# A change to a kernel

A Trainium2 kernel in raw Bass. Each change is traced through the code before it is run; then its result is given, and at the end why.

## The inputs

From the reference program:

~~~python
kernel_name = 'mk_xattn_ffn_d1_seqx_r2_228e2e'
~~~

The reference program's inputs, by name, type and shape:

~~~text
x: float32 [8, 1024, 1024]
ctx_2048: float32 [8, 64, 1024]
mask_BxS2_bk0: bool [8, 64]
L0_ffn_weight: float32 [1024, 1024]
L0_ffn_lora_A: float32 [8, 16, 1024]
L0_ffn_lora_B: float32 [8, 1024, 16]
L0_ffn_router_w: float32 [8, 1024]
~~~

## The kernel

This version passes the check below. Parts that the changes do not touch are left out, as marked.

~~~python
import concourse.bass as bass
from concourse import mybir
from contextlib import ExitStack
def xattn_lora_moe_kernel(
    nc: bass.Bass,
    x_in: bass.AP,
    xT_in: bass.AP,
    ctx_in: bass.AP,
    ctxT_in: bass.AP,
    wT_in: bass.AP,
    bT_in: bass.AP,
    out: bass.AP,
):
    f32 = mybir.dt.float32
    f32r = mybir.dt.float32r
    u8 = mybir.dt.uint8
    u32 = mybir.dt.uint32
    ALU = mybir.AluOpType
    ACT = mybir.ActivationFunctionType
    AX = mybir.AxisListType
    P = 128
    NT, _, D = x_in.shape
    NB, _, _, M = ctxT_in.shape
    ER, O = bT_in.shape
    WC = wT_in.shape[2]
    LR = WC - O
    E = LR - ER
    R = ER // E
    C = D // P
    HC = C // 2
    H = 512
    TPB = NT // NB
    CW = ctx_in.shape[2]
    T2 = 2 * P
    XS = 8
    XF = 4
    XA = 5
    Q = 4
    QP = P // Q
    DQ = D // Q
    EQ = E // Q
    TS = 2
    QS = Q // TS
    EPS = 1e-5
    SCALING = 2.0
    SCALE = float(D) ** -0.5
    MASKED = 1e30
    assert D == 2 * H and O == 2 * H and M * 2 == P and ER == P and TPB % XS == 0
    SIDE = WC // 6 * 2
    W0 = O - 2 * SIDE
    GROUPS = [(0, W0 + LR), (W0 + LR, SIDE), (W0 + LR + SIDE, SIDE)]
    OUTS = [(0, W0), (W0, SIDE), (W0 + SIDE, SIDE)]
    G = len(GROUPS)
    WPARTS = 4
    CP = C // WPARTS
    LAST = (NB - 1, TPB - 1)
    def count(tile, per, more=0):
        b, j = tile
        return b * (TPB * per) + (j * per + more)
    def after(tile, n):
        return (tile[0], tile[1] + n)
    def exists(tile):
        return not isinstance(tile[0], int) or tile[0] * TPB + tile[1] < NT
    def slot(tile):
        return tile[1] % XS
    def pairs(tile, per, more=0):
        b, j = tile
        return b * (TPB // 2 * per) + (j // 2 * per + more)
    stack = ExitStack()
    with stack:
        def sb(name, shape, dt=f32):
            return stack.enter_context(nc.sbuf_tensor(name, shape, dt))
        def ps(name, shape):
            return stack.enter_context(nc.psum_tensor(name, shape, f32))
        def sem(name):
            return stack.enter_context(nc.semaphore(name))
        w_hi = sb("w_hi", [P, C, WC], f32r)
        w_lo = sb("w_lo", [P, C, WC], f32r)
        b_hi = sb("b_hi", [P, O], f32r)
        b_lo = sb("b_lo", [P, O], f32r)
        w_raw = [sb(f"w_raw{i}", [P, C, GROUPS[0][1]]) for i in range(2)]
        b_raw = w_raw[1][:, 0:3, :].rearrange("p c n -> p (c n)")[:, 0:O]
        ctxT = sb("ctxT", [P, C, 2 * M], f32r)
        ctx_hi = sb("ctx_hi", [P, D], f32r)
        ctx_lo = sb("ctx_lo", [P, D], f32r)
        ctx_raw = sb("ctx_raw", [P, CW])
        mask_raw = ctx_raw[:, D:CW].bitcast(u8)
        ctxT_raw = sb("ctxT_raw", [P, C, M])
        ctxT_centred = sb("ctxT_centred", [P, C, M])
        ctx_sum = sb("ctx_sum", [P, M])
        mask_f = sb("mask_f", [P, M])
        mask_bias = sb("mask_bias", [P, M])
        any_valid = sb("any_valid", [P, 1])
        x_first = sb("x_first", [P, XF, D])
        xn = sb("xn", [P, D])
        xq = sb("xq", [P, Q, DQ])
        xT_raw = sb("xT_raw", [P, 2, 2, C, P])
        xT_hi = sb("xT_hi", [P, 2, C, P], f32r)
        xT_lo = sb("xT_lo", [P, 2, C, P], f32r)
        sT = sb("sT", [P, T2])
        x2T = sb("x2T", [P, C, P])
# ... lines 102 to 117 left out
        rstd2 = sb("rstd2", [P, 1])
        neg_mean2 = sb("neg_mean2", [P, 1])
        shift2 = sb("shift2", [P, 1])
        s_part = sb("s_part", [P, M])
        s_all = sb("s_all", [P, M])
        neg_max = sb("neg_max", [P, 1])
        e_all = sb("e_all", [P, M])
        e_split = sb("e_split", [P, 2 * M], f32r)
        e_sum = sb("e_sum", [P, 1])
        e_inv = sb("e_inv", [P, 1])
        e_scale = sb("e_scale", [P, 1])
        eT = sb("eT", [P, P], f32r)
        top8 = sb("top8", [P, 8])
        top8_at = sb("top8_at", [P, 8], u32)
        top2_at = sb("top2_at", [P, 2])
        gate_num = sb("gate_num", [P, 1])
        gate_den = sb("gate_den", [P, 1])
        gate_inv = sb("gate_inv", [P, 1])
        gate_b = sb("gate_b", [P, E])
        w_dense = sb("w_dense", [P, E])
        h = sb("h", [P, ER])
        hT_hi = sb("hT_hi", [P, P], f32r)
        hT_lo = sb("hT_lo", [P, P], f32r)
        x_rest = [w_raw[0], w_raw[1], w_raw[1], w_raw[1]]
        x_from = [0, 0, D, 2 * D]
        hq = w_raw[0][:, C - 1, 0:P]
        eq = w_raw[0][:, C - 1, P:2 * P]
        e_raw = w_raw[0][:, C - 1, 2 * P:3 * P]
        sq = w_raw[0][:, C - 2, 0:T2]
        s_raw = w_raw[0][:, C - 3, 0:T2].rearrange("p (i k c) -> p i k c", i=Q, k=2)
        base_ps = [[ps(f"base_ps{g}_{k}", [P, H]) for k in range(2 if g == 0 else 1)] for g in range(G)]
        s_ps = ps("s_ps", [P, H])
        h_ps = ps("h_ps", [P, H])
        ro_ps = ps("ro_ps", [P, D])
        st_ps = ro_ps[:, 0:2 * M]
        et_ps = ro_ps[:, H:H + P]
        def x(tile):
            i = slot(tile) - XF
            if i < 0:
                return x_first[:, slot(tile), :]
            return x_rest[i][:, :, :].rearrange("p c n -> p (c n)")[:, x_from[i]:x_from[i] + D]
        def base_bank(tile, g):
            return base_ps[g][tile[1] % len(base_ps[g])]
        def lr_ps(tile):
            return base_bank(tile, 0)[:, W0:W0 + LR]
        def first_x2T(tile, i):
            if tile == (0, 0):
                return base_bank(tile, 1 + i)[:, :]
            return base_bank(tile, 0)[:, :] if i == 0 else h_ps[:, :]
        def first_e(i):
            return e_split[:, :].rearrange("p (r j) -> p j r", j=Q)[:, 2 * i:2 * i + 2, :]
        def by_blocks(t):
            return t.rearrange("p (j r) -> p j r", r=QP)
        def half(t, i):
            return t[:, i * H:(i + 1) * H]
        def chunks(t, i):
            return t[:, i * HC:(i + 1) * HC, :].rearrange("p c n -> p (c n)")
        def w_columns(t, g):
            c0, n = GROUPS[g]
            return t[:, :, c0:c0 + n]
        def w_part(t, g, r):
            return w_columns(t, g)[:, r * CP:(r + 1) * CP, :]
        def raw_part(g, r):
            return w_raw[g % 2][:, r * CP:(r + 1) * CP, 0:GROUPS[g][1]]
        x_loaded = [sem(f"x_loaded{s}") for s in range(XS)]
        stored = [sem(f"stored{s}") for s in range(XS)]
# ... lines 184 to 189 left out
        ctx_rest_loaded = sem("ctx_rest_loaded")
        first_ctx_half = sem("first_ctx_half")
        first_xT_half = sem("first_xT_half")
        w_loaded = [[sem(f"w_loaded{g}_{r}") for r in range(WPARTS)] for g in range(G)]
        b_loaded = sem("b_loaded")
        CONSTANTS = E + 4
# ... lines 196 to 204 left out
        ctx_mean_done = sem("ctx_mean_done")
        ctx_centred = sem("ctx_centred")
        ctxT_hi_done = sem("ctxT_hi_done")
        ctxT_split = sem("ctxT_split")
        ctx_hi_done = sem("ctx_hi_done")
        ctx_split = sem("ctx_split")
        mask_step = sem("mask_step")
        ln1_step = sem("ln1_step")
# ... lines 213 to 223 left out
        softmax_step = sem("softmax_step")
        exp_done = sem("exp_done")
        e_split_done = sem("e_split_done")
        eT_done = sem("eT_done")
        eT_copied = sem("eT_copied")
        readout_done = sem("readout_done")
        x1_done = sem("x1_done")
# ... lines 231 to 254 left out
        FREE = 2 * G
        out_done = sem("out_done")
        block = stack.enter_context(nc.Block())
        def w_low(engine, g, r):
            engine.wait_ge(w_hi_done[g], r + 1)
            engine.tensor_tensor(w_part(w_lo, g, r), raw_part(g, r), w_part(w_hi, g, r).bitcast(f32),
                                 ALU.subtract).then_inc(w_split[g][r], 1)
        def first_ctx_low(engine, i, done):
            engine.wait_ge(ctx_hi_done, 1)
            engine.tensor_tensor(half(ctx_lo, i), half(ctx_raw, i), half(ctx_hi, i).bitcast(f32),
                                 ALU.subtract).then_inc(done, 1)
        def ctx_low(engine, b):
            engine.wait_ge(ctx_hi_done, b + 1)
            engine.tensor_tensor(ctx_lo[:, :], ctx_raw[:, 0:D], ctx_hi[:, :].bitcast(f32),
                                 ALU.subtract).then_inc(ctx_split, 1)
        @block.sync
        def _(sp):
            def load_x(tile):
                b, j = tile
                sp.dma_start(x(tile), x_in[b * TPB + j]).then_inc(x_loaded[slot(tile)], 16)
            def load_xT(tile):
                b, j = tile
                k = j // 2 % 2
                for i in range(2):
                    sp.dma_start(xT_raw[:, k, i], xT_in[b * TPB + (j + i)]).then_inc(xT_loaded[k][i], 16)
            def load_ctx(b):
                sp.dma_start(ctx_raw[:, :], ctx_in[b]).then_inc(ctx_loaded, 16)
            def load_w(g, r):
                sp.dma_start(raw_part(g, r), w_part(wT_in, g, r)).then_inc(w_loaded[g][r], 16)
            def load_ctxT(b):
                sp.dma_start(ctxT_raw[:, :, :], ctxT_in[b]).then_inc(ctxT_loaded, 16)
            def store(tile):
                b, j = tile
                sp.wait_ge(out_done, count(tile, G, FREE + G))
                sp.dma_start(out[b * TPB + j], x(tile)).then_inc(stored[slot(tile)], 16)
            def exchange(tile):
                sp.wait_ge(xn_done, count(tile, 1, 1))
                for a in range(Q):
                    sp.dma_start(xq[a * QP:(a + 1) * QP, :, :],
                                 xn[:, a * DQ:(a + 1) * DQ]).then_inc(xq_loaded, 16)
            sp.dma_start(ctxT_raw[:, 0:HC, :], ctxT_in[0][:, 0:HC, :]).then_inc(ctxT_loaded, 16)
            sp.dma_start(xT_raw[:, 0, 0, 0:HC, :], xT_in[0][:, 0:HC, :]).then_inc(xT_loaded[0][0], 16)
            sp.dma_start(x((0, 0))[:, 0:H], x_in[0][:, 0:H]).then_inc(x_loaded[0], 16)
# ... lines 298 to 316 left out
            def h_exchange(tile):
                sp.wait_ge(hq_done, count(tile, 1, 1 - 2))
                for i in range(Q):
                    sp.dma_start(h[:, i * QP:(i + 1) * QP], hq[i * QP:(i + 1) * QP, :]).then_inc(h_loaded, 16)
            def e_exchange(tile):
                sp.wait_ge(eq_done, count(tile, 1, 1 - 4))
                for i in range(Q):
                    sp.dma_start(e_raw[:, i * QP:(i + 1) * QP], eq[i * QP:(i + 1) * QP, :]).then_inc(e_loaded, 16)
            def s_exchange(tile):
                sp.wait_ge(sq_done, pairs(tile, 1, 1 - 2))
                for i in range(Q):
                    sp.dma_start(s_raw[:, i].rearrange("p k c -> p (k c)"),
                                 sq[i * QP:(i + 1) * QP, :]).then_inc(s_loaded, 16)
            def step(tile, first=False):
                b, j = tile
                if exists(after(tile, 2)) and not first:
                    exchange(after(tile, 2))
                if exists(after(tile, 3)) and not first:
                    e_exchange(after(tile, 3))
                store(tile)
                if exists(after(tile, 1)) and not first:
                    h_exchange(after(tile, 1))
                if exists(after(tile, XA)):
                    bx, jx = after(tile, XA)
                    if not isinstance(b, int) or b > 0 or jx >= XS:
                        sp.wait_ge(stored[jx % XS], b * (16 * TPB // XS) + 16 * (jx // XS))
                    elif jx == XF + 1:
                        sp.wait_ge(b_split, 1)
                    load_x(after(tile, XA))
                if first:
                    sp.wait_ge(xT_split, pairs((0, 2), 2, 2))
                    load_xT((0, 6))
                if j % 2 == 0 and exists(after(tile, 4)):
                    s_exchange(after(tile, 4))
                if j % 2 == 1 and exists(after(tile, 7)):
                    sp.wait_ge(xT_split, pairs(after(tile, 3), 2, 2))
                    load_xT(after(tile, 7))
                if j == 1 and exists((b, TPB)):
                    sp.wait_ge(ctx_split, b + 1)
                    sp.wait_ge(mask_step, b * 3 + 3)
                    load_ctx(b + 1)
                    sp.wait_ge(ctx_centred, b + 1)
                    load_ctxT(b + 1)
            for j in range(TPB):
                step((0, j), first=(j == 0))
            with sp.Fori(1, NB - 1) as b:
                for j in range(TPB):
                    step((b, j))
            for j in range(TPB - 1):
                step((NB - 1, j))
            for g in range(G):
                o0, n = OUTS[g]
                sp.wait_ge(out_done, count(LAST, G, FREE + g + 1))
                sp.dma_start(out[NT - 1][:, o0:o0 + n], x(LAST)[:, o0:o0 + n]).then_inc(stored[slot(LAST)], 16)
            for s in range(XS):
                sp.wait_ge(stored[s], 16 * NT // XS + (16 * (G - 1) if s == slot(LAST) else 0))
        @block.gpsimd
        def _(pool):
            pool.memset(one_dth[:, :], 1.0 / D).then_inc(constants_ready, 1)
            pool.memset(ident[:, :], 0.0).then_inc(ident_zeroed, 1)
            pool.wait_ge(ident_zeroed, 1)
            pool.affine_select(out=ident[:, :], in_=ident[:, :], compare_op=ALU.not_equal, fill=1.0,
                               base=0, pattern=[[-1, P]], channel_multiplier=1).then_inc(constants_ready, 1)
            pool.memset(neg_half[:, :], -0.5).then_inc(constants_ready, 1)
            pool.memset(eps_sum[:, :], EPS * D).then_inc(constants_ready, 1)
            for e in range(E):
                pool.memset(iota8[:, e:e + 1], float(e)).then_inc(constants_ready, 1)
            pool.wait_ge(constants_ready, CONSTANTS)
            def norm1(tile):
                pool.wait_ge(ln1_step, count(tile, 2, 2))
                pool.tensor_tensor(var_eps1[:, :], sum_sq1[:, :], eps_sum[:, :], ALU.add).then_inc(var_eps1_done, 1)
                pool.wait_ge(var_eps1_done, count(tile, 1, 1))
                pool.tensor_tensor(rstd1[:, :], var_eps1[:, :], neg_half[:, :], ALU.pow).then_inc(rstd1_done, 1)
            def norm2(tile):
                pool.wait_ge(ln2_step, count(tile, 4, 4))
                pool.tensor_tensor(rstd2[:, :], var_eps2[:, :], neg_half[:, :], ALU.pow).then_inc(rstd2_done, 1)
                pool.wait_ge(neg_mean2_done, count(tile, 1, 1))
                pool.wait_ge(rstd2_done, count(tile, 1, 1))
                pool.tensor_tensor(shift2[:, :], neg_mean2[:, :], rstd2[:, :], ALU.mult).then_inc(shift2_done, 1)
            def step(tile):
                if exists(after(tile, 3)):
                    norm1(after(tile, 3))
                if exists(after(tile, 2)):
                    norm2(after(tile, 2))
            norm1((0, 0))
            first_ctx_low(pool, 0, first_ctx_half)
            pool.wait_ge(xT_split, 2)
            w_low(pool, 0, 0)
            norm2((0, 0))
            norm1((0, 1))
            pool.wait_ge(x2T_hi_done, 1)
            w_low(pool, 0, 3)
            pool.wait_ge(w_split[1][3], 1)
            w_low(pool, 1, 2)
            norm2((0, 1))
            pool.wait_ge(h_done, 1)
            w_low(pool, 2, 0)
            norm1((0, 2))
            norm1((0, 3))
            norm2((0, 2))
            norm1((0, 4))
            norm2((0, 3))
            for j in range(2, TPB):
                step((0, j))
            with pool.Fori(1, NB - 1) as b:
                for j in range(TPB):
                    step((b, j))
            for j in range(TPB):
                step((NB - 1, j))
        @block.scalar
        def _(act):
            def ctxT_high(b):
                act.wait_ge(ctx_centred, b + 1)
                act.copy(ctxT[:, :, 0:M], ctxT_centred[:, :, :]).then_inc(ctxT_hi_done, 1)
            def ctx_high(b):
                act.wait_ge(ctx_loaded, b * 16 + 16)
                if isinstance(b, int) and b == 0:
                    act.wait_ge(ctx_rest_loaded, 16)
                act.wait_ge(readout_done, count((b, 0), 2))
                act.copy(ctx_hi[:, :], ctx_raw[:, 0:D]).then_inc(ctx_hi_done, 1)
            def norm1_mean(tile):
                b, j = tile
                xs = x(tile)
                junk = x2T[:, :, :].rearrange("p c n -> p (c n)")
                act.wait_ge(x_loaded[slot(tile)], b * (16 * TPB // XS) + 16 * (j // XS + 1))
                if isinstance(b, int) and tile == (0, 0):
# ... lines 443 to 447 left out
            def norm1_squares(tile):
                xs = x(tile)
                junk = x2T[:, :, :].rearrange("p c n -> p (c n)")
                act.wait_ge(ln1_step, count(tile, 2, 1))
                act.activation(junk, xs, ACT.Square, bias=neg_mean1[:, :], accum_out=sum_sq1[:, :]).then_inc(ln1_step, 1)
            def xT_high(tile, i):
                b, j = tile
                k = j // 2 % 2
                act.wait_ge(xT_loaded[k][i], b * (16 * TPB // 4) + 16 * (j // 4 + 1))
                if isinstance(b, int) and tile == (0, 0):
                    act.wait_ge(xT_rest_loaded[i], 16)
                act.wait_ge(sT_done, pairs(tile, 1))
                act.copy(xT_hi[:, i], xT_raw[:, k, i]).then_inc(xT_hi_done, 1)
            def sT_copy(tile):
                act.wait_ge(sT_done, pairs(tile, 1, 1))
                act.wait_ge(scores_done, count(tile, 1))
                act.copy(sT[:, :], s_ps[:, 0:T2]).then_inc(sT_copied, 1)
            def softmax_exp(tile):
                act.wait_ge(softmax_step, count(tile, 5, 3))
                act.wait_ge(eq_done, count(tile, 1, -4))
                act.activation(e_all[:, :], s_all[:, :], ACT.Exp, bias=neg_max[:, :],
                               accum_out=e_sum[:, :]).then_inc(exp_done, 1)
                act.activation(e_split[:, 0:M], s_all[:, :], ACT.Exp, bias=neg_max[:, :]).then_inc(exp_done, 1)
            def eT_copy(tile):
                act.wait_ge(e_loaded, count(tile, 16 * Q, 16 * Q * (1 - 4)))
                act.wait_ge(readout_done, count(tile, 2))
                act.copy(eT[:, :], e_raw).then_inc(eT_copied, 1)
            def first_softmax_exp(tile):
                act.wait_ge(softmax_step, count(tile, 5, 3))
                act.wait_ge(e_split_done, count(tile, 1))
                act.wait_ge(x1_done, count(tile, 2))
                act.wait_ge(eT_done, count(tile, 1))
                act.activation(e_all[:, :], s_all[:, :], ACT.Exp, bias=neg_max[:, :],
                               accum_out=e_sum[:, :]).then_inc(exp_done, 1)
                act.activation(first_e(0), by_blocks(s_all[:, :]), ACT.Exp, bias=neg_max[:, :]).then_inc(exp_done, 1)
            def first_eT_copy(tile):
                act.wait_ge(eT_done, count(tile, 1, 1))
                act.wait_ge(readout_done, count(tile, 2))
                act.copy(eT[:, :], et_ps).then_inc(eT_copied, 1)
            def norm2(tile):
                act.wait_ge(shift2_done, count(tile, 1, 1))
                act.wait_ge(x2T_done, count(tile, TS))
                act.activation(xn[:, :], x(tile), ACT.Identity, bias=shift2[:, :],
                               scale=rstd2[:, :]).then_inc(xn_done, 1)
            def x2T_high(tile):
                act.wait_ge(x2T_done, count(tile, TS, TS))
                for i in range(2):
                    act.copy(chunks(xT2_hi[:, tile[1] % 2], i), chunks(x2T, i)).then_inc(x2T_hi_done, 1)
            def gate_exp(tile):
                act.wait_ge(router_step, count(tile, 7, 1))
                act.activation(gate_num[:, :], top8[:, 0:1], ACT.Exp, bias=top8[:, 1:2],
                               scale=-1.0).then_inc(gate_exp_done, 1)
            def hT_high(tile):
                act.wait_ge(h_loaded, count(tile, 16 * Q, 16 * Q * (1 - 2)))
                act.wait_ge(base_done, count(tile, G))
                act.copy(hT_hi[:, :], h[:, :]).then_inc(hT_hi_done, 1)
            def first_hT_high(tile):
                act.wait_ge(hT_done, count(tile, 1, 1))
                act.copy(hT_hi[:, :], h_ps[:, 0:P]).then_inc(hT_hi_done, 1)
            def first_sT_copy():
                act.wait_ge(first_sT_done, 1)
                act.copy(sT[:, 0:P], s_ps[:, 0:P]).then_inc(first_sT_copied, 1)
            def second_sT_copy():
                act.wait_ge(sT_done, 1)
                act.copy(sT[:, P:T2], s_ps[:, P:T2]).then_inc(sT_copied, 1)
            def first_norm2(tile):
                act.wait_ge(shift2_done, count(tile, 1, 1))
                act.wait_ge(x2T_done, count(tile, TS))
                for i, done in enumerate([first_xn_half, xn_done]):
                    act.activation(half(xn, i).rearrange("p (c a n) -> p a c n", a=Q, n=QP),
                                   x(tile).rearrange("p (a c n) -> p a c n", a=Q, n=QP)[:, :, i * HC:(i + 1) * HC],
                                   ACT.Identity, bias=shift2[:, :], scale=rstd2[:, :]).then_inc(done, 1)
            def first_x2T_high(tile):
                for i in range(2):
                    act.wait_ge(x2T_done, count(tile, TS, i + 1))
                    act.copy(chunks(xT2_hi[:, tile[1] % 2], i), first_x2T(tile, i)).then_inc(x2T_hi_done, 1)
            def b_high():
                act.wait_ge(b_loaded, 16)
                act.copy(b_hi[:, :], b_raw).then_inc(b_hi_done, 1)
            def w_high(g, r):
                act.wait_ge(w_loaded[g][r], 16)
                act.copy(w_part(w_hi, g, r), raw_part(g, r)).then_inc(w_hi_done[g], 1)
            def step(tile):
                b, j = tile
                nxt, nxt2 = after(tile, 1), after(tile, 2)
                if exists(nxt2):
                    softmax_exp(nxt2)
                if exists(after(tile, 3)):
                    norm1_mean(after(tile, 3))
                    norm1_squares(after(tile, 3))
                gate_exp(tile)
                if j == TPB - 4 and exists((b, TPB)):
                    ctxT_high(b + 1)
                if exists(nxt2):
                    eT_copy(nxt2)
                if exists(nxt):
                    x2T_high(nxt)
                hT_high(tile)
                if j == TPB - 3 and exists((b, TPB)):
                    ctx_high(b + 1)
                if j % 2 == 1 and exists(after(tile, 5)):
                    for i in range(2):
                        xT_high(after(tile, 5), i)
                if exists(nxt2):
                    norm2(nxt2)
            act.dma_start(ctxT_raw[:, HC:C, :], ctxT_in[0][:, HC:C, :]).then_inc(ctxT_rest_loaded, 16)
            act.dma_start(xT_raw[:, 0, 0, HC:C, :], xT_in[0][:, HC:C, :]).then_inc(xT_rest_loaded[0], 16)
            act.dma_start(x((0, 0))[:, H:D], x_in[0][:, H:D]).then_inc(x_rest_loaded[0], 16)
# ... lines 556 to 558 left out
            act.wait_ge(constants_ready, CONSTANTS)
            act.copy(gate_num[:, :], neg_half[:, :]).then_inc(tables_loaded, 1)
            xT_high((0, 0), 0)
            ctxT_high(0)
# ... lines 563 to 620 left out
        def _(dve):
            def mask(b):
                if b == 0:
                    dve.wait_ge(ctx_rest_loaded, 16)
                else:
                    dve.wait_ge(ctx_loaded, b * 16 + 16)
                dve.tensor_copy(mask_f[:, :], mask_raw).then_inc(mask_step, 1)
                dve.wait_ge(mask_step, b * 3 + 1)
                dve.tensor_scalar(mask_bias[:, :], mask_f[:, :], -1.0, MASKED, ALU.add, ALU.mult)\
                   .then_inc(mask_step, 1)
                dve.reduce_max(any_valid[:, :], mask_f[:, :], AX.X).then_inc(mask_step, 1)
            def ctx_sum_chunks(b):
                dve.wait_ge(ctxT_loaded, b * 16 + 16)
                if b == 0:
                    dve.wait_ge(ctxT_rest_loaded, 16)
                dve.tensor_reduce(out=ctx_sum[:, :], in_=ctxT_raw[:, :, :].rearrange("p c m -> p m c"), axis=AX.X,
                                  op=ALU.add).then_inc(ctx_sum_done, 1)
            def ctx_centre(b):
                dve.wait_ge(ctx_mean_done, b + 1)
                dve.tensor_tensor(ctxT_centred[:, :, :], ctxT_raw[:, :, :],
                                  h_ps[:, P:P + M].unsqueeze(1).to_broadcast([P, C, M]),
                                  ALU.subtract).then_inc(ctx_centred, 1)
            def ctxT_low(b):
                dve.wait_ge(ctxT_hi_done, b + 1)
                dve.tensor_tensor(ctxT[:, :, M:2 * M], ctxT_centred[:, :, :], ctxT[:, :, 0:M].bitcast(f32),
                                  ALU.subtract).then_inc(ctxT_split, 1)
            def first_norm1_stats():
                for i, loaded in enumerate([x_loaded[1], x_rest_loaded[1]]):
                    dve.wait_ge(loaded, 16)
                    dve.bn_stats(first_stats1[:, 6 * i:6 * i + 6], half(x((0, 1)), i)).then_inc(first_ln1_step, 1)
                dve.wait_ge(first_ln1_step, 2)
                dve.sem_inc(waits_alone, 1)
                dve.bn_aggr(first_mean_var1[:, :], first_stats1[:, :]).then_inc(first_ln1_step, 1)
                dve.wait_ge(first_ln1_step, 3)
                dve.wait_ge(var_eps1_done, 1)
                dve.tensor_scalar(sum_sq1[:, :], first_mean_var1[:, 1:2], float(D), None, ALU.mult).then_inc(ln1_step, 2)
            def first_x2T_low(tile):
                for i in range(2):
                    dve.wait_ge(x2T_hi_done, count(tile, 2, i + 1))
                    dve.tensor_tensor(chunks(xT2_lo[:, tile[1] % 2], i), first_x2T(tile, i),
                                      chunks(xT2_hi[:, tile[1] % 2], i).bitcast(f32), ALU.subtract).then_inc(x2T_split, 1)
            def b_low():
                dve.wait_ge(b_hi_done, 1)
                dve.tensor_tensor(b_lo[:, :], b_raw, b_hi[:, :].bitcast(f32), ALU.subtract).then_inc(b_split, 1)
            def xT_low(tile, i):
                dve.wait_ge(xT_hi_done, pairs(tile, 2, i + 1))
                dve.tensor_tensor(xT_lo[:, i], xT_raw[:, tile[1] // 2 % 2, i], xT_hi[:, i].bitcast(f32),
                                  ALU.subtract).then_inc(xT_split, 1)
            def first_xT_low(t, i):
                if t == 0:
                    dve.wait_ge(xT_hi_done, 1)
                else:
                    dve.wait_ge(xT_hi_done, 2)
                dve.tensor_tensor(chunks(xT_lo[:, t], i), chunks(xT_raw[:, 0, t], i),
                                  chunks(xT_hi[:, t], i).bitcast(f32), ALU.subtract)\
                   .then_inc(first_xT_half if i == 0 else xT_split, 1)
            def softmax_scores(tile):
                b, j = tile
# ... lines 679 to 682 left out
                dve.wait_ge(s_loaded, pairs(tile, 16 * Q, 16 * Q * (1 - 2)))
                dve.scalar_tensor_tensor(out=by_blocks(s_part[:, :]), in0=s_raw[:, 2:4, k, :], scalar=rstd1[:, :],
                                         in1=by_blocks(mask_bias[:, :]), op0=ALU.mult, op1=ALU.add)\
                   .then_inc(softmax_step, 1)
                dve.wait_ge(softmax_step, count(tile, 5, 1))
                dve.scalar_tensor_tensor(out=by_blocks(s_all[:, :]), in0=s_raw[:, 0:2, k, :], scalar=rstd1[:, :],
                                         in1=by_blocks(s_part[:, :]), op0=ALU.mult, op1=ALU.add)\
                   .then_inc(softmax_step, 1)
                dve.wait_ge(softmax_step, count(tile, 5, 2))
                dve.tensor_reduce(out=neg_max[:, :], in_=s_all[:, :], axis=AX.X, op=ALU.max,
                                  negate=True).then_inc(softmax_step, 1)
            def first_softmax_scores(tile):
                if tile == (0, 0):
                    dve.wait_ge(mask_step, 3)
                dve.wait_ge(rstd1_done, count(tile, 1, 1))
                dve.wait_ge(scores_done, count(tile, 1, 1))
                dve.scalar_tensor_tensor(out=s_part[:, :], in0=st_ps[:, M:2 * M], scalar=rstd1[:, :],
                                         in1=mask_bias[:, :], op0=ALU.mult, op1=ALU.add).then_inc(softmax_step, 1)
                dve.wait_ge(softmax_step, count(tile, 5, 1))
                dve.scalar_tensor_tensor(out=s_all[:, :], in0=st_ps[:, 0:M], scalar=rstd1[:, :],
                                         in1=s_part[:, :], op0=ALU.mult, op1=ALU.add).then_inc(softmax_step, 1)
                dve.wait_ge(softmax_step, count(tile, 5, 2))
                dve.tensor_reduce(out=neg_max[:, :], in_=s_all[:, :], axis=AX.X, op=ALU.max,
                                  negate=True).then_inc(softmax_step, 1)
            def softmax_split(tile):
                dve.wait_ge(exp_done, count(tile, 2, 2))
                dve.tensor_tensor(e_split[:, M:2 * M], e_all[:, :], e_split[:, 0:M].bitcast(f32),
                                  ALU.subtract).then_inc(e_split_done, 1)
                softmax_sum(tile)
            def e_transposes(tile):
                dve.wait_ge(e_split_done, count(tile, 1, 1))
                dve.transpose(eq, e_split[:, :].bitcast(f32)).then_inc(eq_done, 1)
            def s_transposes(tile):
                dve.wait_ge(sT_done, pairs(tile, 1, 1))
                dve.transpose(sq.rearrange("p (j k c) -> p k j c", k=2, c=QP),
                              s_ps[:, 0:T2].rearrange("p (k j c) -> p k j c", k=2, c=QP)).then_inc(sq_done, 1)
            def first_softmax_split(tile):
                dve.wait_ge(exp_done, count(tile, 2, 2))
                dve.tensor_tensor(first_e(1), by_blocks(e_all[:, :]), first_e(0).bitcast(f32),
                                  ALU.subtract).then_inc(e_split_done, 1)
                softmax_sum(tile)
            def softmax_sum(tile):
                dve.reciprocal(e_inv[:, :], e_sum[:, :]).then_inc(softmax_step, 1)
                dve.wait_ge(softmax_step, count(tile, 5, 4))
                dve.tensor_tensor(e_scale[:, :], e_inv[:, :], any_valid[:, :], ALU.mult).then_inc(softmax_step, 1)
            def add_readout(tile):
                dve.wait_ge(softmax_step, count(tile, 5, 5))
                for i in range(2):
                    xh = half(x(tile), i)
                    dve.wait_ge(readout_done, count(tile, 2, i + 1))
                    dve.scalar_tensor_tensor(out=xh, in0=half(ro_ps, i), scalar=e_scale[:, :], in1=xh,
                                             op0=ALU.mult, op1=ALU.add).then_inc(x1_done, 1)
            def norm2_stats(tile):
                dve.wait_ge(x1_done, count(tile, 2, 2))
                for i in range(2):
                    dve.bn_stats(stats2[:, 6 * i:6 * i + 6], half(x(tile), i)).then_inc(ln2_step, 1)
            def norm2_moments(tile):
                dve.wait_ge(ln2_step, count(tile, 4, 2))
                dve.sem_inc(waits_alone, 1)
                dve.bn_aggr(mean_var2[:, :], stats2[:, :]).then_inc(ln2_step, 1)
                dve.wait_ge(ln2_step, count(tile, 4, 3))
                dve.tensor_scalar(var_eps2[:, :], mean_var2[:, 1:2], EPS, None, ALU.add).then_inc(ln2_step, 1)
                dve.tensor_scalar(neg_mean2[:, :], mean_var2[:, 0:1], -1.0, None, ALU.mult).then_inc(neg_mean2_done, 1)
# ... lines 746 to 752 left out
            def x2T_low(tile):
                k = tile[1] % 2
                for i in range(2):
                    dve.wait_ge(x2T_hi_done, count(tile, 2, i + 1))
                    dve.tensor_tensor(chunks(xT2_lo[:, k], i), chunks(x2T, i), chunks(xT2_hi[:, k], i).bitcast(f32),
                                      ALU.subtract).then_inc(x2T_split, 1)
            def router_top(tile):
# ... lines 760 to 767 left out
                dve.tensor_copy(top2_at[:, :], top8_at[:, 0:2]).then_inc(router_step, 1)
            def router_gate(tile, turned=False):
                dve.wait_ge(gate_exp_done, count(tile, 1, 1))
                dve.tensor_scalar(gate_den[:, :], gate_num[:, :], 1.0, 1.0 / SCALING, ALU.add, ALU.mult)\
# ... lines 772 to 780 left out
                if turned:
                    for i in range(EQ):
                        dve.scalar_tensor_tensor(out=h[:, :].rearrange("p (i r j) -> p i j r", i=EQ, r=R)[:, i],
# ... lines 784 to 786 left out
                                                 .to_broadcast([P, Q, R]),
                                                 op0=ALU.mult, op1=ALU.mult).then_inc(h_half if i == 0 else h_done, 1)
                    return
                dve.scalar_tensor_tensor(out=h[:, :].rearrange("p (e r) -> p e r", r=R),
                                         in0=lr_ps(tile)[:, 0:ER].rearrange("p (e r) -> p e r", r=R),
# ... lines 792 to 794 left out
            def hT_low(tile):
                dve.wait_ge(hT_hi_done, count(tile, 1, 1))
                dve.tensor_tensor(hT_lo[:, :], h[:, :], hT_hi[:, :].bitcast(f32),
                                  ALU.subtract).then_inc(hT_split, 1)
            def first_hT_low(tile):
                dve.wait_ge(hT_hi_done, count(tile, 1, 1))
                dve.tensor_tensor(hT_lo[:, :], h_ps[:, 0:P], hT_hi[:, :].bitcast(f32),
                                  ALU.subtract).then_inc(hT_split, 1)
            def h_transposes(tile):
                dve.wait_ge(h_done, count(tile, 1, 1))
                dve.transpose(hq, h[:, :]).then_inc(hq_done, 1)
            def add_base(tile, g):
                o0, n = OUTS[g]
                xg = x(tile)[:, o0:o0 + n]
                dve.wait_ge(base_done, count(tile, G, g + 1))
                dve.tensor_tensor(xg, base_bank(tile, g)[:, 0:n], xg, ALU.add).then_inc(out_done, 1)
            def step(tile):
                b, j = tile
                nxt, nxt2 = after(tile, 1), after(tile, 2)
                if exists(nxt2):
                    softmax_split(nxt2)
                    e_transposes(nxt2)
                if j % 2 == 0 and exists(after(tile, 4)):
                    xT_low(after(tile, 4), 0)
                if j % 2 == 1 and exists(after(tile, 3)):
                    xT_low(after(tile, 3), 1)
                router_top(tile)
                router_gate(tile)
                h_transposes(tile)
                if j == TPB - 4 and exists((b, TPB)):
                    ctx_centre(b + 1)
                if j == TPB - 3 and exists((b, TPB)):
                    mask(b + 1)
                if exists(nxt):
                    for i in range(TS):
                        x2_transposes(nxt, i)
                if j % 2 == 1 and exists(after(tile, 3)):
                    s_transposes(after(tile, 3))
                if exists(nxt2):
                    add_readout(nxt2)
                    norm2_stats(nxt2)
                hT_low(tile)
                if exists(nxt2):
                    norm2_moments(nxt2)
                if j == TPB - 3 and exists((b, TPB)):
                    ctx_low(dve, b + 1)
                if exists(nxt):
                    x2T_low(nxt)
                if j == TPB - 5 and exists((b, TPB)):
                    ctx_sum_chunks(b + 1)
                if j == TPB - 4 and exists((b, TPB)):
                    ctxT_low(b + 1)
                if exists(after(tile, 3)):
                    softmax_scores(after(tile, 3))
            def add_bases(tile):
                for g in range(G):
                    add_base(tile, g)
# ... lines 852 to 880 left out
            for i in range(2):
                xT_low((0, 2), i)
            router_gate((0, 0), turned=True)
            first_x2T_low((0, 1))
            w_low(dve, 2, 1)
# ... lines 886 to 897 left out
            router_top((0, 1))
            router_gate((0, 1), turned=True)
            first_softmax_scores((0, 3))
            xT_low((0, 4), 0)
# ... lines 902 to 911 left out
            for b in range(NB):
                for j in range(2 if b == 0 else 0, TPB):
                    step((b, j))
                    add_bases((b, j))
        @block.tensor
        def _(pe):
            def three(out_, a_hi, a_lo, w_h, w_l, start, stop, again=False):
                pe.matmul(out_, a_hi, w_h, start=start, stop=False, skip_group_check=again)
                pe.matmul(out_, a_hi, w_l, start=False, stop=False, skip_group_check=again)
                return pe.matmul(out_, a_lo, w_h, start=False, stop=stop, skip_group_check=again)
            def ctx_mean(b):
                pe.wait_ge(ctx_sum_done, b + 1)
                pe.matmul(h_ps[:, P:P + M], one_dth[:, :], ctx_sum[:, :], start=True, stop=True).then_inc(ctx_mean_done, 1)
            def first_scores(i):
                pe.wait_ge(first_xT_half, i + 1)
                cols = s_ps[:, i * P:(i + 1) * P]
                for c in range(C):
                    if c == HC:
                        pe.wait_ge(xT_split, i + 1)
                    pe.matmul(cols, ctxT[:, c, :], xT_hi[:, i, c, :], start=(c == 0), stop=False)
                    mm = pe.matmul(cols, ctxT[:, c, :], xT_lo[:, i, c, :], start=False, stop=(c == C - 1))
                mm.then_inc(first_sT_done if i == 0 else sT_done, 1)
            def pair_scores(tile):
                b, j = tile
                if j % TPB == 0:
                    pe.wait_ge(ctxT_split, b + j // TPB + 1)
                pe.wait_ge(xT_split, pairs(tile, 2, 2))
                for c in range(C):
                    pe.matmul(s_ps[:, 0:T2], ctxT[:, c, :], xT_hi[:, :, c, :], start=(c == 0), stop=False)
                    mm = pe.matmul(s_ps[:, 0:T2], ctxT[:, c, :], xT_lo[:, :, c, :], start=False, stop=(c == C - 1))
                mm.then_inc(sT_done, 1)
            def first_x2_transposes(tile):
                for i, done in enumerate([first_xn_half, xn_done]):
                    pe.wait_ge(done, count(tile, 1, 1))
                    for c in range(HC):
                        k = (i * HC + c) * P
                        mm = pe.transpose(first_x2T(tile, i)[:, c * P:(c + 1) * P], xn[:, k:k + P], ident[:, :])
                    mm.then_inc(x2T_done, 1)
            def warm(n):
                for _ in range(n):
                    pe.matmul(base_bank((0, 1), 0)[:, 0:P], one_dth[:, :], one_dth[:, :], start=True, stop=True)
            def scores(tile):
                k = tile[1] % 2
                pe.wait_ge(sT_copied, pairs(tile, 1, 1))
                pe.wait_ge(x1_done, count(tile, 2))
                pe.transpose(st_ps, sT[:, k * P:(k + 1) * P], ident[:, :]).then_inc(scores_done, 1)
            def e_transpose(tile):
                pe.wait_ge(e_split_done, count(tile, 1, 1))
                pe.transpose(et_ps, e_split[:, :].bitcast(f32), ident[:, :]).then_inc(eT_done, 1)
            def readout(tile):
                b, j = tile
                first = isinstance(b, int) and tile == (0, 0)
                if j % TPB == 0 and not first:
                    pe.wait_ge(ctx_split, b + j // TPB + 1)
                pe.wait_ge(eT_copied, count(tile, 1, 1))
                for i in range(2):
                    if first:
                        pe.wait_ge(first_ctx_half if i == 0 else ctx_split, 1)
                    pe.matmul(half(ro_ps, i), eT[:, :], half(ctx_hi, i), start=True, stop=False)
                    pe.matmul(half(ro_ps, i), eT[:, :], half(ctx_lo, i), start=False, stop=True)\
                      .then_inc(readout_done, 1)
            def base(tile, g, chunks_):
                k = tile[1] % 2
                ps_ = base_bank(tile, g)[:, 0:GROUPS[g][1]]
                if chunks_[0] == 0:
                    pe.wait_ge(out_done, count(tile, G, FREE - len(base_ps[g]) * G + g + 1))
                for c in chunks_:
                    if g == 0 and c % HC == 0:
                        pe.wait_ge(x2T_split, count(tile, 2, c // HC + 1))
                    mm = three(ps_, xT2_hi[:, k, c, :], xT2_lo[:, k, c, :], w_columns(w_hi, g)[:, c, :],
                               w_columns(w_lo, g)[:, c, :], c == 0, g == 0 and c == C - 1)
                if g == 0 and c == C - 1:
                    mm.then_inc(lr_done, 1)
            def first_base(g, product, chunks_):
                ps_ = base_bank((0, 0), g)[:, 0:GROUPS[g][1]]
                for c in chunks_:
# ... lines 988 to 993 left out
                    if g == 0 and c % HC == 0 and product == 1:
                        pe.wait_ge(x2T_split, c // HC + 1)
                    a = xT2_lo if product == 1 else xT2_hi
                    w = w_lo if product == 2 else w_hi
                    mm = pe.matmul(ps_, a[:, 0, c, :], w_columns(w, g)[:, c, :], start=(product == 0 and c == 0),
                                   stop=(g == 0 and product == 2 and c == C - 1))
                if g == 0 and product == 2 and c == C - 1:
                    mm.then_inc(lr_done, 1)
            def h_transpose(tile):
                pe.wait_ge(h_half, count(tile, 1, 1))
                pe.wait_ge(h_done, count(tile, 1, 1))
                pe.transpose(h_ps[:, 0:P], h[:, :], ident[:, :]).then_inc(hT_done, 1)
            def lora_second(tile, g):
# ... lines 1007 to 1010 left out
                three(base_bank(tile, g)[:, 0:n], hT_hi[:, :], hT_lo[:, :], b_hi[:, o0:o0 + n], b_lo[:, o0:o0 + n],
                      False, True, again=(g == 0)).then_inc(base_done, 1)
            def step(tile):
                b, j = tile
                nxt2 = after(tile, 2)
                base(tile, 0, range(C))
                if j == TPB - 4 and exists((b, TPB)):
                    ctx_mean(b + 1)
                base(tile, 1, range(C))
                if j % 2 == 1 and exists(after(tile, 3)):
                    pe.wait_ge(sq_done, pairs(after(tile, 3), 1, -2))
                    pair_scores(after(tile, 3))
                if exists(nxt2):
                    readout(nxt2)
                base(tile, 2, range(C))
                for g in range(G):
                    lora_second(tile, g)
# ... lines 1028 to 1031 left out
            warm(5)
            pe.wait_ge(ctxT_split, 1)
            first_scores(0)
            pe.wait_ge(first_sT_copied, 1)
# ... lines 1036 to 1098 left out
def kernel(x, ctx_2048, mask_BxS2_bk0, L0_ffn_weight, L0_ffn_lora_A, L0_ffn_lora_B, L0_ffn_router_w):
    import numpy as np
    import concourse.bacc as bacc
    from concourse import mybir as mb
    from concourse.bass_utils import run_bass_kernel_spmd
    P = 128
    def by_contraction(a):
        n, d = a.shape
        return np.ascontiguousarray(a.T.reshape(d // P, P, n).transpose(1, 0, 2))
    def by_blocks(a):
        n, d = a.shape
        return np.ascontiguousarray(a.reshape(4, n // 4, d).transpose(1, 0, 2).reshape(n, d))
    def by_fourths(a):
        n, d = a.shape
        return np.ascontiguousarray(a.reshape(n // 4, 4, d).transpose(1, 0, 2).reshape(n, d))
    def by_quadrants(a):
        n, d = a.shape
        return np.ascontiguousarray(a.T.reshape(4, d // P, P // 4, n).transpose(0, 2, 1, 3).reshape(P, d // P, n))
    x, ctx, mask = np.asarray(x), np.asarray(ctx_2048), np.asarray(mask_BxS2_bk0)
    weight, lora_a, lora_b, router = (
        np.asarray(a) for a in (L0_ffn_weight, L0_ffn_lora_A, L0_ffn_lora_B, L0_ffn_router_w))
    B, S, D = x.shape
    E, R, _ = lora_a.shape
    O = weight.shape[0]
    w0 = O - 2 * ((O + E * R + E) // 6 * 2)
    mask_words = np.ascontiguousarray(mask).view(np.float32)[:, None, :].repeat(P, axis=1)
    arrays = {
        "x": np.ascontiguousarray(x.reshape(B * S // P, P, D)),
        "xT": np.stack([by_contraction(rows if i < 4 else by_fourths(rows))
                        for i, rows in enumerate(x.reshape(B * S // P, P, D))]),
        "ctx": np.concatenate([np.stack([by_blocks(np.concatenate([rows, rows])) for rows in ctx]), mask_words], axis=2),
        "ctxT": np.stack([by_contraction(rows) for rows in ctx]),
        "wT": by_quadrants(np.concatenate([weight[:w0], lora_a.reshape(E * R, D), router, weight[w0:]])),
        "bT": by_blocks(lora_b.transpose(0, 2, 1).reshape(E * R, O)),
    }
    nc = bacc.Bacc("TRN2", target_bir_lowering=False, num_devices=1)
    args = [nc.dram_tensor(f"in_{n}", a.shape, mb.dt.from_np(a.dtype), kind="ExternalInput").ap()
            for n, a in arrays.items()]
    out = nc.dram_tensor("out", (B * S // P, P, O), mb.dt.float32, kind="ExternalOutput").ap()
    xattn_lora_moe_kernel(nc, *args, out)
    r = run_bass_kernel_spmd(nc, [{f"in_{n}": a for n, a in arrays.items()}], core_ids=[0])
    return r.results[0]["out"].reshape(B, S, O)
~~~

## The check

Each version is built for the chip and then run in the instruction-level simulator with its race detector on. The run must end, and the outputs must be finite and agree with the reference within bounds. A version can fail by a data race, a semaphore race, a deadlock, NaN or inf, wrong values, a read of memory that it has not written, or a refusal by the build. The simulator fills memory that was never written with NaN and refuses most reads of bytes that still belong to an earlier tile.

## Change 1, to the kernel above

~~~diff
--- before.py
+++ after.py
@@ -86,7 +86,6 @@
         ctx_raw = sb("ctx_raw", [P, CW])
         mask_raw = ctx_raw[:, D:CW].bitcast(u8)
         ctxT_raw = sb("ctxT_raw", [P, C, M])
-        ctxT_centred = sb("ctxT_centred", [P, C, M])
         ctx_sum = sb("ctx_sum", [P, M])
         mask_f = sb("mask_f", [P, M])
         mask_bias = sb("mask_bias", [P, M])
@@ -127,6 +126,7 @@
         e_inv = sb("e_inv", [P, 1])
         e_scale = sb("e_scale", [P, 1])
         eT = sb("eT", [P, P], f32r)
+        eT_up = sb("eT_up", [P, P], f32r)
         top8 = sb("top8", [P, 8])
         top8_at = sb("top8_at", [P, 8], u32)
         top2_at = sb("top2_at", [P, 2])
@@ -165,7 +165,11 @@
                 return base_bank(tile, 1 + i)[:, :]
             return base_bank(tile, 0)[:, :] if i == 0 else h_ps[:, :]
         def first_e(i):
-            return e_split[:, :].rearrange("p (r j) -> p j r", j=Q)[:, 2 * i:2 * i + 2, :]
+            return e_split[:, :].rearrange("p (l r j) -> p l j r", l=2, j=Q)[:, i]
+        def e_part(i):
+            return e_split[:, :].rearrange("p (j l r) -> p l j r", l=2, j=Q)[:, i]
+        def by_keys(t):
+            return t.rearrange("p (j r) -> p j r", j=Q)
         def by_blocks(t):
             return t.rearrange("p (j r) -> p j r", r=QP)
         def half(t, i):
@@ -355,7 +359,7 @@
                     sp.wait_ge(ctx_split, b + 1)
                     sp.wait_ge(mask_step, b * 3 + 3)
                     load_ctx(b + 1)
-                    sp.wait_ge(ctx_centred, b + 1)
+                    sp.wait_ge(ctxT_split, b + 1)
                     load_ctxT(b + 1)
             for j in range(TPB):
                 step((0, j), first=(j == 0))
@@ -427,7 +431,7 @@
         def _(act):
             def ctxT_high(b):
                 act.wait_ge(ctx_centred, b + 1)
-                act.copy(ctxT[:, :, 0:M], ctxT_centred[:, :, :]).then_inc(ctxT_hi_done, 1)
+                act.copy(ctxT[:, :, 0:M], ctxT_raw[:, :, :]).then_inc(ctxT_hi_done, 1)
             def ctx_high(b):
                 act.wait_ge(ctx_loaded, b * 16 + 16)
                 if isinstance(b, int) and b == 0:
@@ -467,11 +471,12 @@
                 act.wait_ge(eq_done, count(tile, 1, -4))
                 act.activation(e_all[:, :], s_all[:, :], ACT.Exp, bias=neg_max[:, :],
                                accum_out=e_sum[:, :]).then_inc(exp_done, 1)
-                act.activation(e_split[:, 0:M], s_all[:, :], ACT.Exp, bias=neg_max[:, :]).then_inc(exp_done, 1)
+                act.activation(e_part(0), by_keys(s_all[:, :]), ACT.Exp, bias=neg_max[:, :]).then_inc(exp_done, 1)
             def eT_copy(tile):
                 act.wait_ge(e_loaded, count(tile, 16 * Q, 16 * Q * (1 - 4)))
                 act.wait_ge(readout_done, count(tile, 2))
                 act.copy(eT[:, :], e_raw).then_inc(eT_copied, 1)
+                act.copy(eT_up[M:P, :], e_raw[0:M, :]).then_inc(eT_copied, 1)
             def first_softmax_exp(tile):
                 act.wait_ge(softmax_step, count(tile, 5, 3))
                 act.wait_ge(e_split_done, count(tile, 1))
@@ -479,11 +484,12 @@
                 act.wait_ge(eT_done, count(tile, 1))
                 act.activation(e_all[:, :], s_all[:, :], ACT.Exp, bias=neg_max[:, :],
                                accum_out=e_sum[:, :]).then_inc(exp_done, 1)
-                act.activation(first_e(0), by_blocks(s_all[:, :]), ACT.Exp, bias=neg_max[:, :]).then_inc(exp_done, 1)
+                act.activation(first_e(0), by_keys(s_all[:, :]), ACT.Exp, bias=neg_max[:, :]).then_inc(exp_done, 1)
             def first_eT_copy(tile):
                 act.wait_ge(eT_done, count(tile, 1, 1))
                 act.wait_ge(readout_done, count(tile, 2))
                 act.copy(eT[:, :], et_ps).then_inc(eT_copied, 1)
+                act.copy(eT_up[M:P, :], et_ps[0:M, :]).then_inc(eT_copied, 1)
             def norm2(tile):
                 act.wait_ge(shift2_done, count(tile, 1, 1))
                 act.wait_ge(x2T_done, count(tile, TS))
@@ -637,12 +643,12 @@
                                   op=ALU.add).then_inc(ctx_sum_done, 1)
             def ctx_centre(b):
                 dve.wait_ge(ctx_mean_done, b + 1)
-                dve.tensor_tensor(ctxT_centred[:, :, :], ctxT_raw[:, :, :],
+                dve.tensor_tensor(ctxT_raw[:, :, :], ctxT_raw[:, :, :],
                                   h_ps[:, P:P + M].unsqueeze(1).to_broadcast([P, C, M]),
                                   ALU.subtract).then_inc(ctx_centred, 1)
             def ctxT_low(b):
                 dve.wait_ge(ctxT_hi_done, b + 1)
-                dve.tensor_tensor(ctxT[:, :, M:2 * M], ctxT_centred[:, :, :], ctxT[:, :, 0:M].bitcast(f32),
+                dve.tensor_tensor(ctxT[:, :, M:2 * M], ctxT_raw[:, :, :], ctxT[:, :, 0:M].bitcast(f32),
                                   ALU.subtract).then_inc(ctxT_split, 1)
             def first_norm1_stats():
                 for i, loaded in enumerate([x_loaded[1], x_rest_loaded[1]]):
@@ -706,7 +712,7 @@
                                   negate=True).then_inc(softmax_step, 1)
             def softmax_split(tile):
                 dve.wait_ge(exp_done, count(tile, 2, 2))
-                dve.tensor_tensor(e_split[:, M:2 * M], e_all[:, :], e_split[:, 0:M].bitcast(f32),
+                dve.tensor_tensor(e_part(1), by_keys(e_all[:, :]), e_part(0).bitcast(f32),
                                   ALU.subtract).then_inc(e_split_done, 1)
                 softmax_sum(tile)
             def e_transposes(tile):
@@ -718,7 +724,7 @@
                               s_ps[:, 0:T2].rearrange("p (k j c) -> p k j c", k=2, c=QP)).then_inc(sq_done, 1)
             def first_softmax_split(tile):
                 dve.wait_ge(exp_done, count(tile, 2, 2))
-                dve.tensor_tensor(first_e(1), by_blocks(e_all[:, :]), first_e(0).bitcast(f32),
+                dve.tensor_tensor(first_e(1), by_keys(e_all[:, :]), first_e(0).bitcast(f32),
                                   ALU.subtract).then_inc(e_split_done, 1)
                 softmax_sum(tile)
             def softmax_sum(tile):
@@ -963,12 +969,16 @@
                 first = isinstance(b, int) and tile == (0, 0)
                 if j % TPB == 0 and not first:
                     pe.wait_ge(ctx_split, b + j // TPB + 1)
-                pe.wait_ge(eT_copied, count(tile, 1, 1))
+                pe.wait_ge(eT_copied, count(tile, 2, 1))
                 for i in range(2):
-                    if first:
-                        pe.wait_ge(first_ctx_half if i == 0 else ctx_split, 1)
                     pe.matmul(half(ro_ps, i), eT[:, :], half(ctx_hi, i), start=True, stop=False)
-                    pe.matmul(half(ro_ps, i), eT[:, :], half(ctx_lo, i), start=False, stop=True)\
+                if first:
+                    pe.wait_ge(first_ctx_half, 1)
+                    pe.wait_ge(ctx_split, 1)
+                pe.wait_ge(eT_copied, count(tile, 2, 2))
+                for i, e in enumerate([eT, eT_up]):
+                    rows = slice(i * M, (i + 1) * M)
+                    pe.matmul(half(ro_ps, i), e[rows, :], half(ctx_lo, i)[rows, :], start=False, stop=True)\
                       .then_inc(readout_done, 1)
             def base(tile, g, chunks_):
                 k = tile[1] % 2
@@ -1126,7 +1136,7 @@
         "x": np.ascontiguousarray(x.reshape(B * S // P, P, D)),
         "xT": np.stack([by_contraction(rows if i < 4 else by_fourths(rows))
                         for i, rows in enumerate(x.reshape(B * S // P, P, D))]),
-        "ctx": np.concatenate([np.stack([by_blocks(np.concatenate([rows, rows])) for rows in ctx]), mask_words], axis=2),
+        "ctx": np.concatenate([np.stack([np.concatenate([by_blocks(rows)] * 2) for rows in ctx]), mask_words], axis=2),
         "ctxT": np.stack([by_contraction(rows) for rows in ctx]),
         "wT": by_quadrants(np.concatenate([weight[:w0], lora_a.reshape(E * R, D), router, weight[w0:]])),
         "bT": by_blocks(lora_b.transpose(0, 2, 1).reshape(E * R, O)),
~~~

### Trace

1. The hunks in order.
 - `ctxT_centred` is removed (C·M·4 = 2048 bytes per partition) and `eT_up` is added (512 bytes). SBUF use shrinks.
 - `first_e` changes its column map; `e_part` and `by_keys` are new views.
 - The sync queue's wait before `load_ctxT` moves from `ctx_centred` to `ctxT_split`.
 - `ctxT_high`, `ctx_centre` and `ctxT_low` use `ctxT_raw`, centred in place.
 - `softmax_exp`, `first_softmax_exp` and both splits write `e_split` in a new order.
 - `eT_copy` and `first_eT_copy` each gain a second copy into `eT_up[M:P, :]`, with a second increment of `eT_copied`.
 - `readout` is reordered. Both `ctx_hi` matmuls go first, then the waits, then two matmuls over 64 rows each.
 - The host's `ctx` rows are permuted per copy instead of over the doubled block.

2. In-place centring: is `ctxT_raw` overwritten too early? `ctx_sum_chunks` and `ctx_centre` both read it on the Vector engine, and `ctx_centre` waits `ctx_mean_done`, which follows `ctx_sum_done`. `ctxT_high` waits `ctx_centred, b + 1`, and `ctxT_low` waits `ctxT_hi_done, b + 1`. The next load must follow both readers: `sp.wait_ge(ctxT_split, b + 1)` is the increment of `ctxT_low(b)`, which itself follows `ctxT_high(b)`. For b=0 that needs the value 1, produced during the start-up; at b=1 it needs 2, produced at `j == TPB - 4` of batch 0. The load therefore stays behind the last reader, with no cycle.

3. Does the new key order agree with the host?
 - Host: `by_blocks(rows)` on 64 rows puts rows[16j+r] at row 4r+j, and the doubled copy places the same at 64+4r+j.
 - First path: `"p (l r j) -> p l j r"` with l=2, j=4 gives r=16, so column 64l+4r+j takes key 16j+r from `by_keys`. Transposed, row 64l+4r+j is that key. Agreed.
 - Steady path: `e_part` puts key 16j+r of part l at column 32j+16l+r. The 32×32 transposes and `e_exchange` send column 32j+c to row 4c+j, because 32 partitions of 128 values fold into 128 rows of 32. With c=16l+r the row is 64l+4r+j. Agreed again.
 - Operand shapes are [P,4,16] on both sides of each activation and subtraction.

4. Do the 64-row matmuls compute the right product? For i=0, `eT[0:64]` (high part) meets `ctx_lo[0:64]` columns 0:512. For i=1, `eT_up[64:128]`, a copy of rows 0:64, meets `ctx_lo[64:128]` columns 512:1024. Only the low×low product is dropped, which is tiny. Operand start partitions match (0 and 64), and the two row tiles write different banks of `ro_ps`. `eT_up[0:64]` is never written and never read.

5. `eT_copied` counts: tile t gives 2t+1 and 2t+2. `readout` waits `count(tile, 2, 1)` and later `count(tile, 2, 2)`: 1 and 2 for tile 0, 3 and 4 for tile 1, 9 and 10 for tile 4. The counts are consistent. For overwriting `eT` and `eT_up`, both copies come after `readout_done, count(tile, 2)`, meaning every earlier readout is complete.

6. Steady path sources: the second copy in `eT_copy` reads `e_raw`, which is SBUF. Could the next `e_exchange` overwrite it? That exchange waits on `eq_done` for its own tile, whose exponentials come after the previous tile's `eT_copy` on ScalarE, and the Trainium skill describes that engine's queue as strict FIFO. The added copy sits before the next `softmax_exp`, so the chain still covers it.

7. First path sources: does anything protect `et_ps` during the second copy? `et_ps = ro_ps[:, H:H + P]`, so it lies in the second bank of `ro_ps`, the same bank as `half(ro_ps, 1)` and its first 128 columns. `first_eT_copy` now does two reads:
 `act.copy(eT[:, :], et_ps).then_inc(eT_copied, 1)`
 `act.copy(eT_up[M:P, :], et_ps[0:M, :]).then_inc(eT_copied, 1)`
 For tile (0,0), the first raises `eT_copied` to 1 and the second to 2. `readout` passes `pe.wait_ge(eT_copied, count(tile, 2, 1))`, which is ≥ 1, at the end of the first copy. It then issues i=0 into bank 0 and i=1, `half(ro_ps, 1)` with `start=True`, into columns 512:1024 on all 128 partitions. The second copy still has to read partitions 0:64 of columns 512:640.
 The only wait that names it, `count(tile, 2, 2)`, comes after that write is issued. In the earlier version the single copy was the only reader of `et_ps`, and `count(tile, 1, 1)` stood before both writes.

8. Could another line close it? For tile (0,0) the remaining waits, `first_ctx_half` and `ctx_split`, also come after the two high matmuls, and neither is tied to the second copy. Matmul i=0 delays i=1 by time only; that is not an ordering. ScalarE's queue order constrains ScalarE, not TensorE. The other early tiles taking the first path have the same form: tile 1 passes at 3 while the copy producing 4 may still read. The calls of `first_eT_copy` and of the early readouts are in left-out lines. The printed definitions and `first = ... tile == (0, 0)` show that they pair up, and the first two-row wait is inside `readout` itself. The Trainium skill's PSUM page says two engines on one bank and quadrant at once is a collision, and that the hardware does not arbitrate, so this is a real fault and not merely a formal one.

9. The moved waits for tile (0,0): `ctx_hi` was covered by `first_ctx_half`, since `first_ctx_low` waits `ctx_hi_done, 1`. The high matmuls now rely on `eT_copied` alone. If `ctx_high(0)` precedes `first_eT_copy((0, 0))` on ScalarE, FIFO order covers it; that order is in left-out lines and stays undecided.
 `ctx_lo` is still covered, as both waits precede the low matmuls.

10. Weighing: layout, arithmetic, semaphore counts, space and the in-place centring hold. The unprotected access is the second read of `et_ps` against the start of `half(ro_ps, 1)`, present on every schedule as a missing order and met at the first tile. With the overlap narrow in time, values might even come out right, but a race detector should report it. The forecast is a data race between ScalarE's second copy and TensorE's high matmul into the second bank of `ro_ps`.

Verdict before the run: it fails with a data race (chance of passing: 8 in 100).

### Result

The version failed with a data race.

~~~text
PsumBankConflict: PSUM bank conflict (core 0): PE WRITE(ro_ps) and the earlier Activation READ(ro_ps) both use PSUM bank 7, partitions 0-31, and nothing orders them: the earlier instruction is Activation instruction #19 and engine PE is only synchronized with Activation instructions through #18.
Prior Instruction I-1090 : ACT TensorCopy out=[dt.float32r@eT_up_set+8192:[[128, 64], [1, 128]]] in=[dt.float32@ro_ps_set+512:[[1024, 64], [1, 128]]]  update:S[eT_copied]++1
Current Instruction I-6469 :  PE Matmult out=[dt.float32@ro_ps_set+512:[[1024, 128], [1, 512]]] in=[dt.float32r@ctx_hi_set+512:[[1024, 128], [1, 512]], dt.float32r@eT_set:[[128, 128], [1, 128]]] start_tensor_calc=True stop_tensor_calc=False tile_size=(128, 128) tile_position=(0, 0) 
~~~

## Trying a fix

Step 7 found this fault. Activation instruction #19 is its second copy, reading `ro_ps_set+512` on 64 partitions into `eT_up`; I-6469 is the high matmul for i=1 in bank 7, synchronized only through #18. That matmul needs the tile's second `eT_copied` increment.

~~~diff
--- before.py
+++ after.py
@@ -970,6 +970,6 @@
                 if j % TPB == 0 and not first:
                     pe.wait_ge(ctx_split, b + j // TPB + 1)
-                pe.wait_ge(eT_copied, count(tile, 2, 1))
                 for i in range(2):
+                    pe.wait_ge(eT_copied, count(tile, 2, i + 1))
                     pe.matmul(half(ro_ps, i), eT[:, :], half(ctx_hi, i), start=True, stop=False)
                 if first:
~~~

The high matmul into the second bank now waits for 2t+2, after both reads of `et_ps`; the first still starts at 2t+1. The second copy needs nothing from this readout, so no cycle arises. No count or space changes, and the later wait is merely redundant. The main risk left is `ctx_hi` at tile (0,0), which likely follows ScalarE order, since the i=0 matmul drew no report. Chance of passing: 88 in 100.

The patched version passed the check.

The run confirms that the reported conflict is gone, in the simulator; the patched version was not run on a chip. The patch cures the fault: the i=1 high matmul now waits for the last read of its bank. The i=0 high matmul, which writes the other bank, can still overlap the second copy. It gives up that overlap for i=1, also on the steady path, where `eT_copy` reads SBUF and needs no such order. The later wait for `count(tile, 2, 2)` stays and is redundant. The remark on `ctx_hi` rested on left-out lines.

## Why change 1 failed

The rule comes from the message and from the PSUM page of the Trainium skill: TensorE and ScalarE must not use one bank and quadrant at once, and the hardware does not arbitrate. Before the change, one copy read `et_ps`, and its increment stood before both writes. If the two overlapped on a chip, the collision would raise an error and the read could return wrong data; not run.

The trace in hindsight. The forecast was right, and step 7 decided it.

Step 8 was wrong to say that the printed definitions and `first` show that the calls pair up: the calls are in left-out lines, and `first` only singles out tile (0,0) inside `readout`. Its "the first two-row wait is inside `readout` itself" says nothing clear. Step 7 also assumed a call of `first_eT_copy`; the message bears that out, since the read it reports goes from `ro_ps` into `eT_up`.

Step 9 left open whether `ctx_high(0)` precedes `first_eT_copy((0, 0))`. In the patched version `readout` still has no wait besides `eT_copied` before its first read of `ctx_hi` at tile (0,0), and the run met no complaint. That settles the doubt for the simulator, though the deciding lines stay unprinted.

Step 10 said that the fault is met at the first tile; the message gives no tile, so that is likely only.

To carry over. When a second reader of a PSUM bank is added with its own semaphore increment, check that another engine's next write to that bank, in a quadrant that is read, is ordered after the last read and not only after the first. A wait for the last reader's count gives that order if it stands before the write; the same wait further down comes too late.
